# A change to a kernel

A Trainium2 kernel in raw Bass. Each change is traced through the code before it is run; then its result is given, and at the end why.

## The inputs

From the reference program:

~~~python
kernel_name = 'mk_seq_preln_d1_jaxref_r8_88c9b0'
~~~

The reference program's inputs, by name, type and shape:

~~~text
L0_attn_x: float32 [2, 512, 256]
L0_attn_W_qkv: float32 [6144, 256]
L0_attn_conv_w: float32 [6144, 4]
L0_attn_W_ab: float32 [32, 256]
L0_attn_b_ab: float32 [32]
L0_attn_W_g: float32 [2048, 256]
L0_attn_W_o: float32 [256, 2048]
L0_ffn_Wr: float32 [256, 12]
L0_ffn_br: float32 [12]
L0_ffn_w1: float32 [12, 256, 640]
L0_ffn_b1: float32 [12, 640]
L0_ffn_w2: float32 [12, 640, 256]
L0_ffn_b2: float32 [12, 256]
L0_ffn_Wp1: float32 [256, 128]
L0_ffn_bp1: float32 [128]
L0_ffn_Wp2: float32 [128, 1]
L0_ffn_bp2: float32 [1]
~~~

## The kernel

This version passes the check below. Parts that the changes do not touch are left out, as marked.

~~~python
from contextlib import ExitStack
import numpy as np
import concourse.bass as bass
from concourse import mybir
F32 = mybir.dt.float32
U32 = mybir.dt.uint32
F32R = mybir.dt.float32r
ALU = mybir.AluOpType
ACT = mybir.ActivationFunctionType
AX = mybir.AxisListType
P = 128
B, SEQ, D = 2, 512, 256
TOK = B * SEQ
NT = TOK // P
NC = SEQ // P
KD = D // P
HEADS = 16
TAPS = 4
HG = 2
GROUPS = HEADS // HG
M = HG * NT
BLK = 32
NB = P // BLK
E, TOPK, I = 12, 3, 640
# ... lines 25 to 27 left out
STREAMS = HG * B
SLOTS = NC * STREAMS
FRONT_STEPS = 7 * HG * B
SUB_STEPS = 2 * (BLK - 1)
SUB_BACK, SUB_OUT = 24, 6
SUB_FRONT = SUB_STEPS - SUB_BACK - SUB_OUT
SUB_SLOT = 4
SUB_TAPS = 7
TURN_AT = 8
def block_kernel(nc, x, wqkvg, convw, wab, bab, wo, wr, br, w1, b1, w2, b2, wp1, bp1, wp2, bp2, out):
    with ExitStack() as ctx:
# ... lines 39 to 42 left out
        bank = [ctx.enter_context(nc.psum_tensor(f"bank{i}", [P, 512], F32)) for i in range(8)]
        decay_dram = nc.dram_tensor("decay_rows", [HEADS, TOK], F32).ap()
        chunk_decay_dram = nc.dram_tensor("chunk_decay_rows", [HEADS, NT], F32).ap()
# ... lines 46 to 49 left out
        normedT = sb("normedT", [P, KD, TOK])
# ... lines 51 to 59 left out
        wab_sb = att_sb("wab_sb", [P, KD, 2 * HEADS])
# ... lines 61 to 64 left out
        chunk_decay = att_sb("chunk_decay", [P, HEADS, NT])
        qT = att_sb("qT", [P, 2, HG, TOK])
        kT = att_sb("kT", [P, 2, HG, TOK])
        gated = att_sb("gated", [P, 2, HG, TOK])
        vk = att_sb("vk", [P, 2, 2, HG, NT, P])
# ... lines 70 to 75 left out
        qk_scales = att_sb("qk_scales", [P, 2, HG, NT, 4])
        w_sb = att_sb("w_sb", [P, 2, KD, 4, P])
        cw_sb = att_sb("cw_sb", [P, 2, 3, TAPS])
        decay_bc = att_sb("decay_bc", [P, B, SEQ])
        wo_sb = att_sb("wo_sb", [P, 2, HG, D])
# ... lines 81 to 99 left out
        def matmul_parts(out, lhs, rhs, first, last):
            for i, (a, b) in enumerate(((0, 0), (0, 1), (1, 0))):
# ... lines 102 to 120 left out
        w_in = [sem("w_in_head0"), sem("w_in_head1")]
# ... lines 122 to 155 left out
                    ks_done, rhs_done, y_done, y_copied, gain_done, inner_done, inner_scaled, o_done, state_done, o_turned, o_gated,
                    wo_done, wo_added, front_step, sub_step, h_mm, h_relu, h_split, y_mm, y_acc, w_high, w_split)
        def ahead(what):
            return 4 if what is wo_added else 1
        in_x, in_small = sem("in_x"), sem("in_small")
        consts, var_ready, std_ready, normed_ready = sem("consts"), sem("var_ready"), sem("std_ready"), sem("normed_ready")
        turned, turned_sb = sem("turned"), sem("turned_sb")
        ab_ready, ab_z, ab_exp, ab_sig = sem("ab_ready"), sem("ab_z"), sem("ab_exp"), sem("ab_sig")
        rows_ready, rows_sb, decay_cols, chunk_in = sem("rows_ready"), sem("rows_sb"), sem("decay_cols"), sem("chunk_in")
        dram_rows, decay_sb = sem("dram_rows"), sem("decay_sb")
        step1 = sem("step1")
        with nc.Block() as block:
            @block.sync
            def _(sp):
# ... lines 170 to 181 stand in the diff
                nc.gpsimd.memset(ones[:, :], 1.0).then_inc(consts, 1)
                nc.gpsimd.memset(eps_col[:, :], LN_EPS).then_inc(consts, 1)
                nc.gpsimd.memset(half[:, :], 0.5).then_inc(consts, 1)
                nc.gpsimd.memset(conv_far[:, :, :], 0.0).then_inc(consts, 1)
                nc.gpsimd.memset(invT[:, :, :], 0.0).then_inc(consts, 1)
                nc.gpsimd.memset(inv_low[:, :, :], 0.0).then_inc(consts, 1)
                nc.gpsimd.memset(impulse_rows, 0.0).then_inc(consts, 1)
                pool.wait_ge(consts, 8)
                nc.gpsimd.affine_select(out=ident[:, :], in_=ident[:, :], compare_op=ALU.not_equal, fill=1.0,
                                        base=0, pattern=[[-1, P]], channel_multiplier=1).then_inc(consts, 1)
                for counted in by_group:
                    pool.sem_inc(counted, ahead(counted))
            @block.vector
            def _(dve):
# ... lines 196 to 204 left out
                for k in range(4):
                    dve.wait_ge(turned, k + 1)
                    nc.vector.tensor_copy(normedT[:, k // 2, (k % 2) * 512:(k % 2 + 1) * 512], bank[k][:, :]).then_inc(turned_sb, 1)
# ... lines 208 to 241 left out
            def _(pe):
                pe.wait_ge(consts, 9)
                pe.wait_ge(normed_ready, 1)
                for k in range(KD):
                    for n in range(NT):
                        b_no = 2 * k + n // 4
                        s = nc.tensor.transpose(bank[b_no][:, (n % 4) * P:(n % 4 + 1) * P], normed[:, n, k * P:(k + 1) * P],
# ... lines 249 to 253 left out
                for n in range(NT):
                    for k in range(KD):
                        s = nc.tensor.matmul(bank[4][:, n * 32:(n + 1) * 32], normedT[:, k, n * P:(n + 1) * P], wab_sb[:, k, :],
                                             start=k == 0, stop=k == KD - 1)
# ... lines 258 to 268 left out
        PAIRS = HG * B
        KS_SLOTS = SLOTS - STREAMS
        LAST = GROUPS - 1
# ... lines 272 to 275 left out
        def tokens(b, c=None):
            return slice(b * SEQ, (b + 1) * SEQ) if c is None else slice(b * SEQ + c * P, b * SEQ + (c + 1) * P)
        def slot(i):
            c, s_no = divmod(i, STREAMS)
            hh, b = divmod(s_no, B)
# ... lines 281 to 283 left out
        with nc.Block() as block:
            @block.sync
            def _(sp):
                def load_w(g, hh):
                    sp.dma_start(w_sb[:, hh, :, :, :], wqkvg[bass.ds(g * HG + hh, 1)].squeeze(0)).then_inc(w_in[hh], 16)
                    sp.dma_start(cw_sb[:, hh, :, :], convw[bass.ds(g * HG + hh, 1)].squeeze(0)).then_inc(w_in[hh], 16)
                def load_decay(g, hh, b):
                    sp.dma_start(decay_bc[:, b, :], decay_dram[bass.ds(g * HG + hh, 1), b * SEQ:(b + 1) * SEQ].squeeze(0)
                                 .partition_broadcast(P)).then_inc(decay_in[b], 16)
                def during_front(g, last, sub_g, back_g):
                    for p in range(PAIRS):
                        hh, b = divmod(p, B)
                        if p == 1 and sub_g is not None:
                            after_substitution(sub_g, back_g)
                        if last and hh == HG - 1:
                            break
                        until(sp, post_k, PAIRS, g, p + 1)
                        load_decay(g + (hh + 1) // HG, (hh + 1) % HG, b)
                        if b == B - 1 and not last:
                            until(sp, post_m, 2 * PAIRS, g, 2 * p + 2)
                            load_w(g + 1, hh)
# ... lines 305 to 311 left out
                def after_substitution(g, back_g):
                    until(sp, inverted, 1, g, 1)
                    sp.dma_start(invT_dram.rearrange("i m j t -> (i m) j t"), sub_inv).then_inc(inv_out, 16)
                    until(sp, inverse_t, 1, g, 1)
                    sp.dma_start(inv_dram.rearrange("i m j t -> (i m) j t"), sub_in).then_inc(inv_out, 16)
                    sp.wait_ge(inv_out, g * 32 + 32)
                    until(sp, y_done, SLOTS, back_g, 0)
                    for i in range(NB):
                        sp.dma_start(invT[i * BLK:(i + 1) * BLK, :, i * BLK:(i + 1) * BLK],
                                     invT_dram[i].rearrange("m j t -> j m t")).then_inc(inv_in, 16)
                    for i in range(2):
                        sp.dma_start(inv64[i * BLK:(i + 1) * BLK, :, i * BLK:(i + 1) * BLK],
                                     inv_dram[i].rearrange("m j t -> j m t")).then_inc(inv_in, 16)
                    sp.dma_start(inv32, inv_dram[2].rearrange("m j t -> j m t")).then_inc(inv_in, 16)
                def load_wo(g, par):
# ... lines 327 to 336 stand in the diff
                        g = it * 2 + half_no
                        parity[0] = 1 - half_no
                        load_wo(g, half_no)
                        during_front(g + 1, False, g, g)
                load_wo(LAST - 1, 0)
                during_front(LAST, True, LAST - 1, LAST - 1)
                after_substitution(LAST, LAST)
                load_wo(LAST, 1)
                sp.wait_ge(inv_in, GROUPS * 112)
            @block.tensor
            def _(pe):
                def front(g, par, back_g, merge_g):
                    def project(p, types):
                        hh, b = divmod(p, B)
                        if b == 0 and types[0] == 0:
                            pe.wait_ge(w_in[hh], g * 32 + 32)
                        for typ in types:
# ... lines 354 to 359 left out
                            for k in range(KD):
                                s = nc.tensor.matmul(bank[typ][:, :], w_sb[:, hh, k, typ, :], normedT[:, k, tokens(b)],
                                                     start=k == 0, stop=k == KD - 1)
# ... lines 363 to 377 left out
                    def chunk_products(p):
                        hh, b = divmod(p, B)
                        until(pe, silu_done, 4 * PAIRS, g, 4 * p + 2)
                        for c in range(NC):
# ... lines 382 to 384 left out
                            kk = kT[:, par, hh, tokens(b, c)]
                            nc.tensor.matmul(o[:, 0:P], kk, kk, start=True, stop=True)
                            s = nc.tensor.matmul(o[:, P:2 * P], kk, qT[:, par, hh, tokens(b, c)], start=True, stop=True)
                            if c % 2 == 1:
                                s.then_inc(products, 1)
                    def turn_k(p):
                        hh, b = divmod(p, B)
                        until(pe, sums_read, PAIRS, g, p + 1)
                        for c in range(NC):
                            s = nc.tensor.transpose(bank[4][:, c * P:(c + 1) * P], kT[:, par, hh, tokens(b, c)], ident[:, :])
# ... lines 395 to 420 left out
                def merge(g, par, stage, front_g):
# ... lines 422 to 434 left out
                    if stage == 2:
                        until(pe, silu_done, 4 * PAIRS, front_g, 4 * PAIRS, alone=True)
                        until(pe, merge_v, 5, g, 1, alone=True)
                        for m in range(M):
                            w = slice(m * BLK, (m + 1) * BLK)
# ... lines 440 to 463 left out
                def back(g, par, front_g):
                    def output_read(j):
                        if j < STREAMS:
                            until(pe, inner_scaled, SLOTS, g, j + 1)
                        else:
                            until(pe, o_done, KS_SLOTS, g, j - STREAMS + 1)
                    for i in range(SLOTS + 3):
                        if STREAMS <= i < SLOTS:
                            c, s_no, hh, b, m = slot(i)
                            until(pe, state_done, KS_SLOTS, g, i - STREAMS + 1)
                            until(pe, y_copied, SLOTS, g, i - 2)
                            nc.tensor.matmul(bank[i % 3][:, 0:P], kT[:, par, hh, tokens(b, c)], state[:, s_no, :],
                                             start=True, stop=True).then_inc(ks_done, 1)
                        if 1 <= i <= SLOTS:
# ... lines 478 to 484 left out
                            if c == 0:
                                if j >= 3:
                                    until(pe, y_copied, SLOTS, g, j - 2)
# ... lines 488 to 492 left out
                        if 2 <= i <= SLOTS + 1:
# ... lines 494 to 498 left out
                            if c > 0:
                                nc.tensor.matmul(bk[:, P:2 * P], qT[:, par, hh, tokens(b, c)], state[:, s_no, :],
                                                 start=True, stop=True)
                            until(pe, y_copied, SLOTS, g, j + 1)
# ... lines 503 to 517 left out
                    for n in range(NT):
                        for hh in range(HG):
                            s = nc.tensor.matmul(bank[n // 2][:, (n % 2) * D:(n % 2 + 1) * D], gated[:, par, hh, n * P:(n + 1) * P],
                                                 wo_sb[:, par, hh, :], start=hh == 0, stop=hh == HG - 1)
# ... lines 522 to 524 left out
                with pe.Fori(0, GROUPS // 2 - 1) as it:
                    for half_no in range(2):
                        g = it * 2 + half_no
                        front(g + 1, 1 - half_no, g, g)
                        back(g, half_no, g + 1)
                front(LAST, 1, LAST - 1, LAST - 1)
                back(LAST - 1, 0, LAST)
                until(pe, wo_added, 4, LAST, 0)
                for stage in range(5):
                    merge(LAST, 1, stage, LAST)
                back(LAST, 1, LAST)
            @block.scalar
            def _(act):
                def turn_inverse(g):
                    until(act, inverted, 1, g, 1)
                    nc.scalar.copy(sub_in, sub_inv.rearrange("p a b -> p b a")).then_inc(inverse_t, 1)
                def merge(g, stage):
# ... lines 542 to 544 left out
                    if stage == 1:
                        until(act, merge_mm, 8, g, 3)
                        nc.scalar.copy(inv64[32:64, :, 0:32], blocks_of(bank[1][32:64, :], 32)).then_inc(merge_s, 1)
# ... lines 548 to 550 left out
                    if stage == 3:
                        until(act, merge_mm, 8, g, 8)
                        nc.scalar.copy(invT[0:64, 8:16, 64:128], blocks_of(bank[0][0:64, :], 64)).then_inc(merge_s, 1)
                def front(g, par, sub_g):
                    def outer_taps(u):
                        p, typ = divmod(u, 3)
                        hh, b = divmod(p, B)
                        if b == 0 and typ == 0:
                            act.wait_ge(w_in[hh], g * 32 + 32)
                        until(act, proj_done, 4 * PAIRS, g, 4 * p + typ + 1)
                        until(act, silu_done, 4 * PAIRS, g, (u - 3) // 3 * 4 + typ + 1 if u >= 3 else 0)
                        nc.scalar.activation(conv[:, typ, :], bank[typ][:, :], ACT.Copy,
                                             scale=cw_sb[:, hh, typ, 3:4]).then_inc(far_done, 1)
                        until(act, near_done, 3 * PAIRS, g, max(u - 2, 0))
                        nc.scalar.activation(conv_far[:, typ, 3:512], bank[typ][:, 0:509], ACT.Copy,
                                             scale=cw_sb[:, hh, typ, 0:1]).then_inc(far_done, 1)
                    def silu(u):
                        p, typ = divmod(u, 3)
                        hh, b = divmod(p, B)
# ... lines 570 to 572 left out
                        dst = (qT[:, par, hh, tokens(b)], kT[:, par, hh, tokens(b)], vT[:, p % 2, :])[typ]
                        nc.scalar.activation(dst, conv[:, typ, :], ACT.Silu).then_inc(silu_done, 1)
                        if typ == 2:
                            until(act, proj_done, 4 * PAIRS, g, 4 * p + 4)
                            nc.scalar.activation(gated[:, par, hh, tokens(b)], bank[3][:, :], ACT.Silu).then_inc(silu_done, 1)
                    def square(p, qk):
                        hh, b = divmod(p, B)
                        until(act, silu_done, 4 * PAIRS, g, 4 * p + qk + 1)
                        until(act, sums_done, 2 * PAIRS, g, max(2 * (p - 1) + qk + 1, 0))
                        nc.scalar.activation(squares[:, qk, :], (qT, kT)[qk][:, par, hh, tokens(b)], ACT.Square).then_inc(squared, 1)
                    def scaled_v(p):
                        hh, b = divmod(p, B)
# ... lines 585 to 590 left out
                    for u in range(3 * PAIRS + 2):
# ... lines 592 to 600 left out
                        if u == TURN_AT and sub_g is not None:
                            turn_inverse(sub_g)
                    if sub_g is not None:
                        merge(sub_g, 0)
                        merge(sub_g, 1)
                    scaled_v(PAIRS - 1)
                    if sub_g is not None:
                        merge(sub_g, 2)
                        merge(sub_g, 3)
                def back(g, par):
                    def inner(i):
                        c, s_no, hh, b, m = slot(i)
                        until(act, inner_done, SLOTS, g, i + 1)
                        until(act, o_turned, SLOTS, g, max(i - 1, 0))
                        nc.scalar.activation(o_sb[:, i % 2, :], bank[3 + i % 2][:, 0:P], ACT.Copy,
                                             scale=qk_scales[:, par, hh, b * NC + c, 1:2]).then_inc(inner_scaled, 1)
                    for i in range(SLOTS + 1):
                        if i < SLOTS:
                            until(act, y_done, SLOTS, g, i + 1)
                            until(act, inner_done, SLOTS, g, max(i - 1, 0))
                            nc.scalar.copy(y_sb[:, i % 2, :], bank[i % 3][:, 0:P]).then_inc(y_copied, 1)
                        if i > 0:
                            inner(i - 1)
                front(0, 0, None)
                with act.Fori(0, GROUPS // 2 - 1) as it:
                    for half_no in range(2):
                        g = it * 2 + half_no
                        front(g + 1, 1 - half_no, g)
                        back(g, half_no)
                front(LAST, 1, LAST - 1)
                back(LAST - 1, 0)
                turn_inverse(LAST)
                for stage in range(4):
                    merge(LAST, stage)
                back(LAST, 1)
            @block.gpsimd
            def _(pool):
                def front(g, par):
# ... lines 639 to 647 left out
                    def impulse(p):
                        hh, b = divmod(p, B)
# ... lines 650 to 670 left out
                with pool.Fori(0, GROUPS // 2 - 1) as it:
                    for half_no in range(2):
                        front(it * 2 + (half_no + 1), 1 - half_no)
                front(LAST, 1)
            @block.vector
            def _(dve):
                def substitute(g, k):
                    s, part = divmod(k, 2)
                    rows_n, cols = s + 1, BLK - 1 - s
                    tmp = sub_tmp[0:NB * M, 0:rows_n * cols].rearrange("p (a b) -> p a b", a=rows_n)
                    rest = sub_inv[:, 0:rows_n, s + 1:BLK]
                    if k == 0:
                        dve.wait_ge(blocks_in, g * 16 + 16)
                        until(dve, cleared, 2, g, 2)
                    else:
                        until(dve, sub_step, SUB_STEPS - 1, g, k)
                    if part == 0:
                        ins = nc.vector.tensor_tensor(tmp, sub_inv[:, 0:rows_n, s:s + 1].to_broadcast([NB * M, rows_n, cols]),
                                                      sub_in[:, s:s + 1, s + 1:BLK].to_broadcast([NB * M, rows_n, cols]), ALU.mult)
                    else:
                        ins = nc.vector.tensor_tensor(rest, rest, tmp, ALU.subtract)
                    ins.then_inc(*((sub_step, 1) if k < SUB_STEPS - 1 else (inverted, 1)))
# ... lines 693 to 708 left out
                def front(g, par, sub_g):
# ... lines 710 to 714 left out
                    def inner_taps(u):
                        p, typ = divmod(u, 3)
                        hh, b = divmod(p, B)
                        until(dve, near_done, 3 * PAIRS, g, u + 1)
                        step(nc.vector.scalar_tensor_tensor(conv[:, typ, 1:512], bank[typ][:, 0:511],
                                                            cw_sb[:, hh, typ, 2:3], conv[:, typ, 1:512],
                                                            ALU.mult, ALU.add))
                        nc.vector.scalar_tensor_tensor(conv[:, typ, 2:512], bank[typ][:, 0:510],
                                                       cw_sb[:, hh, typ, 1:2], conv[:, typ, 2:512],
                                                       ALU.mult, ALU.add).then_inc(conv_done, 1)
                    def scales(p):
                        hh, b = divmod(p, B)
# ... lines 727 to 731 left out
                        nc.vector.tensor_tensor(sc[:, :, 3:4], sc[:, :, 3:4],
                                                alpha_beta[:, b * NC:(b + 1) * NC, bass.ds(g * HG + (HEADS + hh), 1)],
                                                ALU.mult).then_inc(scaled, 1)
                    def over_q(p):
                        hh, b = divmod(p, B)
# ... lines 737 to 739 left out
                        step(nc.vector.tensor_tensor(sc[:, :, 2:3], sc[:, :, 1:2],
                                                     decay_from_start[:, b * NC:(b + 1) * NC, bass.ds(g * HG + hh, 1)], ALU.mult))
                    def chunk_mats(p):
                        hh, b = divmod(p, B)
                        until(dve, impulses, PAIRS, g, p + 1)
                        dve.wait_ge(decay_in[b], g * (16 * HG) + 16 * (hh + 1))
                        step(nc.vector.tensor_tensor_scan(decayed[:, :, :].rearrange("p c t -> p (c t)"), decay_bc[:, b, :],
                                                          decayed[:, :, :].rearrange("p c t -> p (c t)"), 0.0, ALU.mult, ALU.add))
                        for c2 in range(2):
                            until(dve, products, 2 * PAIRS, g, 2 * p + c2 + 1)
                            m = hh * NT + b * NC + 2 * c2
                            nc.vector.tensor_tensor(masks[:, par, m:m + 2, :, :],
                                                    bank[6 + c2][:, :].rearrange("p (c a t) -> p c a t", c=2, a=2),
                                                    decayed[:, 2 * c2:2 * c2 + 2, :].unsqueeze(2).to_broadcast([P, 2, 2, P]),
                                                    ALU.mult).then_inc(post_m, 1)
                        until(dve, turned_k, PAIRS, g, p + 1)
                        nc.vector.tensor_tensor(vk[:, par, 1, hh, b * NC:(b + 1) * NC, :],
                                                bank[4][:, :].rearrange("p (c e) -> p c e", c=NC),
                                                decayed[:, :, P - 1:P].to_broadcast([P, NC, P]), ALU.mult).then_inc(post_k, 1)
                    def substitute_some(place):
                        if sub_g is not None and place < SUB_TAPS:
                            for k in range(SUB_STEPS - SUB_FRONT + place * SUB_FRONT // SUB_TAPS,
                                           SUB_STEPS - SUB_FRONT + (place + 1) * SUB_FRONT // SUB_TAPS):
                                substitute(sub_g, k)
                    for p in range(PAIRS):
                        inner_taps(3 * p)
                        substitute_some(3 * p)
                        if p > 0:
                            scales(p - 1)
                        inner_taps(3 * p + 1)
                        substitute_some(3 * p + 1)
                        inner_taps(3 * p + 2)
                        substitute_some(3 * p + 2)
                        if p > 0:
                            chunk_mats(p - 1)
                            over_q(p - 1)
                    p = PAIRS - 1
                    merging = sub_g is not None
                    if merging:
                        merge(sub_g, 0)
                    scales(p)
# ... lines 781 to 794 stand in the diff
                        until(dve, ks_done, KS_SLOTS, g, i - STREAMS + 1)
                        until(dve, y_done, SLOTS, g, i - 1)
                        nc.vector.scalar_tensor_tensor(rhs_sb[:, i % 2, :], bank[i % 3][:, 0:P],
                                                       neg_decay[:, n, bass.ds(g * HG + hh, 1)], vk[:, par, 0, hh, n, :],
                                                       ALU.mult, ALU.add).then_inc(rhs_done, 1)
                    def gain(i):
                        c, s_no, hh, b, m = slot(i)
                        until(dve, gain_done, KS_SLOTS, g, i + 1)
                        if c == 0:
                            nc.vector.tensor_copy(state[:, s_no, :], bank[5][:, 0:P]).then_inc(state_done, 1)
                        else:
                            nc.vector.scalar_tensor_tensor(state[:, s_no, :], state[:, s_no, :],
                                                           chunk_decay[:, bass.ds(g * HG + hh, 1), b * NC + c], bank[5][:, 0:P],
                                                           ALU.mult, ALU.add).then_inc(state_done, 1)
                    def outputs(i):
                        c, s_no, hh, b, m = slot(i)
                        until(dve, inner_scaled, SLOTS, g, i + 1)
                        nc.vector.scalar_tensor_tensor(o_sb[:, i % 2, :], bank[3 + i % 2][:, P:2 * P],
                                                       qk_scales[:, par, hh, b * NC + c, 2:3], o_sb[:, i % 2, :],
                                                       ALU.mult, ALU.add).then_inc(o_done, 1)
                    def gate(c):
                        until(dve, o_turned, SLOTS, g, 4 * c + 4)
                        v = gated[:, par, :, :].rearrange("p h (b t) -> p h b t", b=B)[:, :, :, c * P:(c + 1) * P]
                        nc.vector.tensor_tensor(v, v, bank[6 + c % 2][:, :].rearrange("p (h b t) -> p h b t", h=HG, b=B),
                                                ALU.mult).then_inc(o_gated, 1)
                    for i in range(SLOTS + 3):
                        if STREAMS <= i < SLOTS:
                            right_side(i)
                        if 2 <= i < KS_SLOTS + 2:
                            gain(i - 2)
                        if STREAMS + 2 <= i <= SLOTS + 1:
                            outputs(i - 2)
# ... lines 827 to 857 stand in the diff
        acc = moe_sb("acc", [P, NT, D])
        normed_x = moe_sb("normed_x", [P, NT, D])
        w1_raw, w2_raw = ([moe_sb(f"{w}_raw{par}", shape) for par in range(2)] for w, shape in (("w1", [P, KD, I]), ("w2", [P, KI, D])))
        w1_sb, w2_sb = ([[moe_sb(f"{w}_{part}{par}", shape, F32R) for part in ("high", "low")] for par in range(2)]
                        for w, shape in (("w1", [P, KD, I]), ("w2", [P, KI, D])))
        hT = [[moe_sb(f"hT_{part}{par}", [P, KI, SEQ], F32R) for part in ("high", "low")] for par in range(2)]
        h_raw = moe_sb("h_raw", [P, 4, SEQ])
        x_parts = [moe_sb(f"x_{part}", [P, KD, TOK], F32R) for part in ("high", "low")]
        wr_sb, br_sb = moe_sb("wr_sb", [P, KD, E]), moe_sb("br_sb", [P, E])
        b1_sb, b2_sb = moe_sb("b1_sb", [P, E, KI]), moe_sb("b2_sb", [P, D])
        wp1_sb, bp1_sb, wp2_sb, bp2_sb = moe_sb("wp1_sb", [P, KD, P]), moe_sb("bp1_sb", [P, 1]), moe_sb("wp2_sb", [P, 1]), moe_sb("bp2_sb", [P, 1])
        wp2_bc = moe_sb("wp2_bc", [P, P])
        expert_no = moe_sb("expert_no", [P, E])
        logits, probs = moe_sb("logits", [P, NT, E]), moe_sb("probs", [P, NT, E])
# ... lines 872 to 879 left out
        token_wT = moe_sb("token_wT", [P, TOK])
        pooled, hidden, phi = moe_sb("pooled", [P, 2 * KD]), moe_sb("hidden", [P, B]), moe_sb("phi", [P, B])
        e_small = sem("e_small")
        w1_in, w2_in = [sem("w1_in_even"), sem("w1_in_odd")], [sem("w2_in_even"), sem("w2_in_odd")]
        var3, std3, normed3, turned3, turned_sb3 = sem("var3"), sem("std3"), sem("normed3"), sem("turned3"), sem("turned_sb3")
        logits_ready, shifted, exped, top_shift, top_exp = sem("logits_ready"), sem("shifted"), sem("exped"), sem("top_shift"), sem("top_exp")
        picks, pick_sums, weights_ready, wT_ready, wT_sb = sem("picks"), sem("pick_sums"), sem("weights_ready"), sem("wT_ready"), sem("wT_sb")
        bias_mm, bias_sb = sem("bias_mm"), sem("bias_sb")
        expert_no_ready = sem("expert_no_ready")
        x_high, x_split = sem("x_high"), sem("x_split")
        pool_mm, pool_sb, hid_mm, hid_sb, phi_mm, phi_z, phi_exp = (sem("pool_mm"), sem("pool_sb"), sem("hid_mm"), sem("hid_sb"),
                                                                    sem("phi_mm"), sem("phi_z"), sem("phi_exp"))
        final, stored = sem("final"), sem("stored")
        step3 = sem("step3")
# ... lines 894 to 899 stand in the diff
                def load_expert(pair, par):
                    e = pair * 2 + par
                    until(sp, w_split, 2, e - 1, -1)
                    sp.dma_start(w1_raw[par], w1[bass.ds(e, 1)].squeeze(0).rearrange("(k p) i -> p k i", p=P)).then_inc(w1_in[par], 16)
                    until(sp, w_split, 2, e - 1, 0)
                    sp.dma_start(w2_raw[par], w2[bass.ds(e, 1)].squeeze(0).rearrange("(k p) d -> p k d", p=P)).then_inc(w2_in[par], 16)
                small_loads = [(wr_sb, wr), (br_sb, br.partition_broadcast(P)), (b1_sb, b1), (b2_sb[0:E, :], b2),
                               (wp1_sb, wp1), (bp1_sb, bp1), (wp2_sb, wp2), (bp2_sb, bp2.partition_broadcast(P))]
                for i, (dst, src) in enumerate(small_loads):
                    sp.dma_start(dst, src).then_inc(e_small, 16)
                    if i == 2:
                        load_expert(0, 0)
                load_expert(0, 1)
                with sp.Fori(1, E // 2) as pair:
                    for par in range(2):
                        load_expert(pair, par)
                sp.wait_ge(final, NT)
                sp.dma_start(out.rearrange("(n p) d -> p n d", p=P), resid[:, :, :]).then_inc(stored, 16)
                sp.wait_ge(stored, 16)
            @block.gpsimd
            def _(pool):
                def high_parts(pair, par):
                    until(pool, h_mm, 2 * H_PER, pair * 2 + par - 1, 0, alone=True)
                    wait_alone(pool, w1_in[par], pair * 16 + 16)
                    nc.gpsimd.tensor_copy(w1_sb[par][0], w1_raw[par]).then_inc(w_high, 1)
                    until(pool, y_mm, 2 * Y_PER, pair * 2 + par - 1, 0, alone=True)
                    wait_alone(pool, w2_in[par], pair * 16 + 16)
                    nc.gpsimd.tensor_copy(w2_sb[par][0], w2_raw[par]).then_inc(w_high, 1)
                nc.gpsimd.iota(expert_no, pattern=[[1, E]], base=0, channel_multiplier=0,
# ... lines 929 to 939 stand in the diff
                high_parts(0, 1)
                with pool.Fori(1, E // 2) as pair:
                    for par in range(2):
                        high_parts(pair, par)
            @block.scalar
# ... lines 945 to 953 stand in the diff
                nc.scalar.activation(top_w, top_w, ACT.Exp).then_inc(top_exp, 1)
                def hidden_units(pair, q):
                    for k in range(KI):
                        until(act, h_split, PAIR_UNITS * H_PER, pair, max(q * H_PER + k - 3, 0), alone=True)
                        until(act, h_mm, PAIR_UNITS * H_PER, pair, q * H_PER + k + 1, alone=True)
                        nc.scalar.activation(h_raw[:, (q * KI + k) % 4, :], bank[(q * KI + k) % 4][:, :], ACT.Relu,
                                             bias=b1_sb[:, bass.ds(pair * 2 + q // 2, 1), k])
                        nc.scalar.activation(hT[q % 2][0][:, k, :], bank[(q * KI + k) % 4][:, :], ACT.Relu,
                                             bias=b1_sb[:, bass.ds(pair * 2 + q // 2, 1), k]).then_inc(h_relu, 1)
                act.wait_ge(e_small, 128)
                with act.Fori(0, E // 2) as pair:
                    for q in range(PAIR_UNITS):
                        hidden_units(pair, q)
                act.wait_ge(phi_z, 1)
                nc.scalar.activation(phi, phi, ACT.Exp, scale=-1.0).then_inc(phi_exp, 1)
            @block.tensor
            def _(pe):
                def first_product(pair, q):
                    until(pe, w_split, 4, pair, 2 * (q // 2) + 1)
                    for k in range(KI):
                        until(pe, h_relu, PAIR_UNITS * H_PER, pair, max(q * H_PER + k - 3, 0))
                        for kd in range(KD):
                            s = matmul_parts(bank[(q * KI + k) % 4][:, :], [w[:, kd, k * P:(k + 1) * P] for w in w1_sb[q // 2]],
                                             [x[:, kd, tokens(q % 2)] for x in x_parts], kd == 0, kd == KD - 1)
                        s.then_inc(h_mm, 1)
                def second_product(pair, q):
                    until(pe, w_split, 4, pair, 2 * (q // 2) + 2)
                    until(pe, h_split, PAIR_UNITS * H_PER, pair, (q + 1) * H_PER)
                    for n in range(NC):
                        until(pe, y_acc, PAIR_UNITS * Y_PER, pair, max(q * Y_PER + n - 3, 0))
                        for k in range(KI):
                            s = matmul_parts(bank[4 + n][:, 0:D], [h[:, k, n * P:(n + 1) * P] for h in hT[q % 2]],
# ... lines 986 to 994 stand in the diff
                            s.then_inc(turned3, 1)
                pe.wait_ge(turned_sb3, 4)
                pe.wait_ge(e_small, 128)
                for n in range(NT):
                    for k in range(KD):
# ... lines 1000 to 1009 stand in the diff
                    s = nc.tensor.transpose(bank[6 + n // 4][0:E, (n % 4) * P:(n % 4 + 1) * P], token_w[:, n, :], ident[:, :])
                s.then_inc(wT_ready, 1)
                pe.wait_ge(wT_sb, 1)
                for n in range(NT):
                    s = nc.tensor.matmul(bank[4 + n // 2][:, (n % 2) * D:(n % 2 + 1) * D], token_wT[0:E, n * P:(n + 1) * P], b2_sb[0:E, :],
                                         start=True, stop=True)
                    if n % 2:
                        s.then_inc(bias_mm, 1)
                pe.wait_ge(bias_sb, 4)
                with pe.Fori(0, LAST_PAIR) as pair:
                    for q in range(PAIR_UNITS):
                        second_product(pair, q)
                        first_product(pair + (q + 2) // PAIR_UNITS, (q + 2) % PAIR_UNITS)
                for q in range(PAIR_UNITS):
# ... lines 1024 to 1027 left out
                for k in range(KD):
                    for b in range(B):
                        for c in range(NC):
                            s = nc.tensor.matmul(bank[0][:, k * B + b:k * B + b + 1], acc[:, b * NC + c, k * P:(k + 1) * P], ones[:, 0:1],
# ... lines 1032 to 1034 left out
                for k in range(KD):
                    s = nc.tensor.matmul(bank[1][:, 0:B], wp1_sb[:, k, :], pooled[:, k * B:(k + 1) * B], start=k == 0, stop=k == KD - 1)
                s.then_inc(hid_mm, 1)
                pe.wait_ge(hid_sb, 1)
                nc.tensor.matmul(bank[2][:, 0:B], wp2_bc, hidden, start=True, stop=True).then_inc(phi_mm, 1)
            @block.vector
            def _(dve):
# ... lines 1042 to 1049 left out
                        until(dve, h_relu, PAIR_UNITS * H_PER, pair, q * H_PER + k + 1)
                        low_part(hT[q % 2][1][:, k, :], h_raw[:, (q * KI + k) % 4, :], hT[q % 2][0][:, k, :]).then_inc(h_split, 1)
                def accumulate(pair, q):
                    for n in range(NC):
                        done = q * Y_PER + n
                        until(dve, y_mm, PAIR_UNITS * Y_PER, pair, done + 1)
                        until(dve, y_acc, PAIR_UNITS * Y_PER, pair, max(done - NT + 1, 0))
                        row = (q % 2) * NC + n
                        nc.vector.scalar_tensor_tensor(acc[:, row, :], bank[4 + n][:, 0:D],
                                                       token_w[:, row, bass.ds(pair * 2 + q // 2, 1)], acc[:, row, :],
                                                       ALU.mult, ALU.add).then_inc(y_acc, 1)
                def step(ins):
                    count[0] += 1
                    ins.then_inc(step3, 1)
                    dve.wait_ge(step3, count[0])
# ... lines 1065 to 1073 stand in the diff
                dve.wait_ge(logits_ready, 1)
                step(nc.vector.tensor_tensor(logits, bank[4][:, 0:NT * E].rearrange("p (n e) -> p n e", n=NT),
                                             br_sb.unsqueeze(1).to_broadcast([P, NT, E]), ALU.add))
                step(nc.vector.tensor_reduce(row_max, logits, AX.X, ALU.max))
                nc.vector.tensor_tensor(logits, logits, row_max.unsqueeze(2).to_broadcast([P, NT, E]), ALU.subtract).then_inc(shifted, 1)
                dve.wait_ge(exped, 1)
                step(nc.vector.tensor_reduce(row_sum, probs, AX.X, ALU.add))
                step(nc.vector.reciprocal(row_inv, row_sum))
                step(nc.vector.tensor_tensor(probs, probs, row_inv.unsqueeze(2).to_broadcast([P, NT, E]), ALU.mult))
                for n in range(NT):
                    s = nc.vector.max(top8[:, n, :], probs[:, n, :])
                step(s)
                for n in range(NT):
                    s = nc.vector.max_index(top_idx[:, n, :], top8[:, n, :], probs[:, n, :])
                step(s)
# ... lines 1089 to 1135 left out
                nc.vector.tensor_scalar(pooled, bank[0][:, 0:2 * KD], 1.0 / SEQ, None, ALU.mult).then_inc(pool_sb, 1)
                dve.wait_ge(hid_mm, 1)
                nc.vector.tensor_scalar(hidden, bank[1][:, 0:B], bp1_sb, 0.0, ALU.add, ALU.max).then_inc(hid_sb, 1)
                dve.wait_ge(phi_mm, 1)
                nc.vector.tensor_scalar(phi, bank[2][:, 0:B], bp2_sb, None, ALU.add).then_inc(phi_z, 1)
# ... lines 1141 to 1148 left out
def kernel(**inputs):
# ... lines 1150 to 1152 left out
    def halves(w):
        return w.reshape(KD, P, -1).transpose(1, 0, 2)
# ... lines 1155 to 1158 left out
    arrays = {
        "x": a["attn_x"].reshape(TOK, D),
        "wqkvg": wall.transpose(1, 3, 0, 2).reshape(HEADS, KD, P, 4, P).transpose(0, 2, 1, 3, 4),
        "convw": a["attn_conv_w"].reshape(3, HEADS, P, TAPS).transpose(1, 2, 0, 3),
# ... lines 1163 to 1184 left out
    return r.results[0]["out_y"].reshape(B, SEQ, D)
~~~

## The check

Each version is built for the chip and then run in the instruction-level simulator with its race detector on. The run must end, and the outputs must be finite and agree with the reference within bounds. A version can fail by a data race, a semaphore race, a deadlock, NaN or inf, wrong values, a read of memory that it has not written, or a refusal by the build. The simulator fills memory that was never written with NaN and refuses most reads of bytes that still belong to an earlier tile.

## Change 1, to the kernel above

~~~diff
--- before.py
+++ after.py
@@ -170,12 +170,13 @@
                 sp.dma_start(resid[:, :, :], x.rearrange("(n p) d -> p n d", p=P)).then_inc(in_x, 16)
                 sp.dma_start(wab_sb[:, :, :], wab).then_inc(in_small, 16)
                 sp.dma_start(bab_sb[:, :], bab.partition_broadcast(P)).then_inc(in_small, 16)
+                for hh in range(HG):
+                    sp.dma_start(w_sb[:, hh, :, :, :], wqkvg[hh]).then_inc(w_in[hh], 16)
+                    sp.dma_start(cw_sb[:, hh, :, :], convw[hh]).then_inc(w_in[hh], 16)
                 sp.wait_ge(rows_sb, 3)
                 sp.dma_start(decay_dram, reset_rows).then_inc(dram_rows, 16)
                 sp.dma_start(chunk_decay_dram, chunk_end_rows).then_inc(dram_rows, 16)
                 sp.wait_ge(dram_rows, 32)
-                sp.dma_start(chunk_decay[:, :, :], chunk_decay_dram.partition_broadcast(P)).then_inc(chunk_in, 16)
-                sp.wait_ge(chunk_in, 16)
             @block.gpsimd
             def _(pool):
                 nc.gpsimd.memset(ident[:, :], 0.0).then_inc(consts, 1)
@@ -327,10 +328,9 @@
                     until(sp, wo_added, 4, g, 0)
                     sp.dma_start(wo_sb[:, par, :, :], wo[bass.ds(g * HG, HG)].rearrange("h e d -> e h d")).then_inc(wo_in, 16)
                 parity = [0]
-                load_w(0, 0)
                 load_decay(0, 0, 0)
                 load_decay(0, 0, 1)
-                load_w(0, 1)
+                sp.dma_start(chunk_decay[:, :, :], chunk_decay_dram.partition_broadcast(P)).then_inc(chunk_in, 16)
                 during_front(0, False, None, 0)
                 with sp.Fori(0, GROUPS // 2 - 1) as it:
                     for half_no in range(2):
@@ -781,14 +781,14 @@
                     if merging:
                         merge(sub_g, 1)
                         merge(sub_g, 2)
-                    chunk_mats(p)
                     if merging:
                         merge(sub_g, 3)
+                    chunk_mats(p)
                     over_q(p)
                     if merging:
                         merge(sub_g, 4)
                     assert count[0] == FRONT_STEPS, count[0]
-                def back(g, par, sub_g):
+                def back(g, par, sub_g, among):
                     def right_side(i):
                         c, s_no, hh, b, m = slot(i)
                         n = b * NC + c
@@ -827,31 +827,30 @@
                         if i >= 6 and (i - 6) % 4 == 0:
                             gate((i - 6) // 4)
                         if sub_g is not None and SUB_SLOT <= i < SLOTS:
-                            for k in range((i - SUB_SLOT) * SUB_BACK // (SLOTS - SUB_SLOT),
-                                           (i - SUB_SLOT + 1) * SUB_BACK // (SLOTS - SUB_SLOT)):
+                            for k in range((i - SUB_SLOT) * among // (SLOTS - SUB_SLOT),
+                                           (i - SUB_SLOT + 1) * among // (SLOTS - SUB_SLOT)):
                                 substitute(sub_g, k)
                     for q in range(4):
                         until(dve, wo_done, 4, g, q + 1)
                         nc.vector.tensor_tensor(resid[:, 2 * q:2 * q + 2, :], resid[:, 2 * q:2 * q + 2, :],
                                                 bank[q][:, :].rearrange("p (n d) -> p n d", n=2), ALU.add).then_inc(wo_added, 1)
                     if sub_g is not None:
-                        for k in range(SUB_BACK, SUB_BACK + SUB_OUT):
+                        for k in range(among, min(among + SUB_OUT, SUB_STEPS)):
                             substitute(sub_g, k)
                 front(0, 0, None)
+                dve.wait_ge(chunk_in, 16)
                 for k in range(SUB_STEPS - SUB_FRONT):
                     substitute(0, k)
                 with dve.Fori(0, GROUPS // 2 - 1) as it:
                     for half_no in range(2):
                         g = it * 2 + half_no
                         front(g + 1, 1 - half_no, g)
-                        back(g, half_no, g + 1)
+                        back(g, half_no, g + 1, SUB_BACK)
                 front(LAST, 1, LAST - 1)
-                back(LAST - 1, 0, LAST)
-                for k in range(SUB_STEPS - SUB_FRONT, SUB_STEPS):
-                    substitute(LAST, k)
+                back(LAST - 1, 0, LAST, SUB_STEPS)
                 for stage in range(5):
                     merge(LAST, stage)
-                back(LAST, 1, None)
+                back(LAST, 1, None, 0)
         attention_memory.close()
         def moe_sb(name, shape, dt=F32):
             return sb(name, shape, dt)[tuple(slice(None) for _ in shape)]
@@ -894,6 +893,7 @@
         UNITS, PAIR_UNITS = 2 * E, 4
         H_PER, Y_PER = KI, NC
         LAST_PAIR = E // 2 - 1
+        BATCH_THEN_HALF = [(b, k) for b in range(B) for k in range(KD)]
         with nc.Block() as block:
             @block.sync
             def _(sp):
@@ -929,11 +929,10 @@
                                allow_small_or_imprecise_dtypes=True).then_inc(expert_no_ready, 1)
                 pool.wait_ge(w1_in[0], 16)
                 nc.gpsimd.tensor_copy(w1_sb[0][0], w1_raw[0]).then_inc(w_high, 1)
-                for k in range(4):
-                    w = slice((k % 2) * 512, (k % 2 + 1) * 512)
-                    pool.wait_ge(turned_sb3, k + 1)
-                    pool.wait_ge(x_high, k + 1)
-                    nc.gpsimd.tensor_tensor(x_parts[1][:, k // 2, w], normedT[:, k // 2, w], x_parts[0][:, k // 2, w],
+                for i, (b, k) in enumerate(BATCH_THEN_HALF):
+                    pool.wait_ge(turned_sb3, i + 1)
+                    pool.wait_ge(x_high, i + 1)
+                    nc.gpsimd.tensor_tensor(x_parts[1][:, k, tokens(b)], normedT[:, k, tokens(b)], x_parts[0][:, k, tokens(b)],
                                             ALU.subtract).then_inc(x_split, 1)
                 pool.wait_ge(w2_in[0], 16)
                 nc.gpsimd.tensor_copy(w2_sb[0][0], w2_raw[0]).then_inc(w_high, 1)
@@ -945,9 +944,9 @@
             def _(act):
                 act.wait_ge(var3, 1)
                 nc.scalar.activation(rstd[:, :].unsqueeze(2), mean_var[:, :, 1:2], ACT.Sqrt, bias=eps_col[:, :]).then_inc(std3, 1)
-                for k in range(4):
-                    act.wait_ge(turned_sb3, k + 1)
-                    nc.scalar.copy(x_parts[0][:, k // 2, (k % 2) * 512:(k % 2 + 1) * 512], bank[k][:, :]).then_inc(x_high, 1)
+                for i, (b, k) in enumerate(BATCH_THEN_HALF):
+                    act.wait_ge(turned_sb3, i + 1)
+                    nc.scalar.copy(x_parts[0][:, k, tokens(b)], bank[2 * k + b][:, :]).then_inc(x_high, 1)
                 act.wait_ge(shifted, 1)
                 nc.scalar.activation(probs, logits, ACT.Exp).then_inc(exped, 1)
                 act.wait_ge(top_shift, 1)
@@ -986,9 +985,9 @@
                                              [w[:, k, :] for w in w2_sb[q // 2]], k == 0, k == KI - 1)
                         s.then_inc(y_mm, 1)
                 pe.wait_ge(normed3, 1)
-                for k in range(KD):
-                    for n in range(NT):
-                        b_no = 2 * k + n // 4
+                for b, k in BATCH_THEN_HALF:
+                    for n in range(b * NC, (b + 1) * NC):
+                        b_no = 2 * k + b
                         s = nc.tensor.transpose(bank[b_no][:, (n % 4) * P:(n % 4 + 1) * P], normed_x[:, n, k * P:(k + 1) * P],
                                                 ident[:, :])
                         if n % 4 == 3:
@@ -1000,10 +999,12 @@
                         s = nc.tensor.matmul(bank[4][:, n * E:(n + 1) * E], normedT[:, k, n * P:(n + 1) * P], wr_sb[:, k, :],
                                              start=k == 0, stop=k == KD - 1)
                 s.then_inc(logits_ready, 1)
-                pe.wait_ge(x_split, 4)
+                pe.wait_ge(x_split, 2)
+                pe.wait_ge(x_high, 4)
                 first_product(0, 0)
                 pe.wait_ge(picks, 1)
                 nc.tensor.matmul(bank[5][:, 0:2 * E], ones[:, :], pick_sum, start=True, stop=True).then_inc(pick_sums, 1)
+                pe.wait_ge(x_split, 4)
                 first_product(0, 1)
                 pe.wait_ge(weights_ready, 1)
                 for n in range(NT):
@@ -1065,9 +1066,9 @@
                 layernorm(dve, step).then_inc(var3, 1)
                 dve.wait_ge(std3, 1)
                 apply_norm(dve, step, normed_x).then_inc(normed3, 1)
-                for k in range(4):
-                    dve.wait_ge(turned3, k + 1)
-                    nc.vector.tensor_copy(normedT[:, k // 2, (k % 2) * 512:(k % 2 + 1) * 512], bank[k][:, :]).then_inc(turned_sb3, 1)
+                for i, (b, k) in enumerate(BATCH_THEN_HALF):
+                    dve.wait_ge(turned3, i + 1)
+                    nc.vector.tensor_copy(normedT[:, k, tokens(b)], bank[2 * k + b][:, :]).then_inc(turned_sb3, 1)
                 weights(0, 0, 0)
                 dve.wait_ge(e_small, 128)
                 nc.vector.tensor_copy(wp2_bc, wp2_sb.to_broadcast([P, P]))
~~~

### Trace

1. Hunks in order.
 - Hunk 1: SP loads `w_sb` and `cw_sb` for heads 0 and 1 in the first block, on `w_in[0]` and `w_in[1]`; the `chunk_decay` load and its wait leave that block.
 - Hunk 2: second-block SP drops `load_w(0, 0)` and `load_w(0, 1)` and gains the `chunk_decay` load on `chunk_in`.
 - Hunk 3: VectorE runs `merge(sub_g, 3)` before the last `chunk_mats(p)`; `back` gains `among`.
 - Hunk 4: the substitution ranges use `among`; `dve.wait_ge(chunk_in, 16)` is added; the last group's 62 steps move into `back(LAST - 1, ...)`.
 - Hunks 5 to 10: `BATCH_THEN_HALF` reorders transposes, copies and splits (`turned3`, `turned_sb3`, `x_high`, `x_split`, banks 0 to 3); the PE wait on `x_split` is divided.

2. Weight loads. Two DMAs per head each add 16 to `w_in[hh]`, so group 0 contributes 32, as `load_w(0, hh)` did. PE and ScalarE wait `w_in[hh], g * 32 + 32`, which is 32 at g = 0 and 64 at g = 1. Can a partial count pass? Each DMA adds 16 in total, so 32 needs both complete; the Trainium skill's DMA page says only the full count means landed, and 32 is the full count here. The next `load_w(g + 1, hh)` follows `until(sp, post_m, ...)`, unchanged. `wqkvg[hh]` has the shape of `wqkvg[bass.ds(...)].squeeze(0)`. The semaphores are created at the line for `w_in`, ahead of the first block.

3. Do the early loads overwrite bytes the first block uses? `w_sb` and `cw_sb` have their own `att_sb` calls, before both blocks. The definitions of `normed`, `reset_rows`, `chunk_end_rows` and `impulse_rows` are left out, so whether any of them is a view of `w_sb` is not printed. No printed line makes one such a view.

4. `chunk_decay`. SP still executes `sp.wait_ge(dram_rows, 32)` in the first block, so both DRAM arrays have landed before the second block reads them; `load_decay(0, 0, b)` rests on the same wait. The new load adds 16 to `chunk_in` once, and nothing else printed increments it. The printed reader is `gain(i)` for c > 0, in VectorE `back`. `dve.wait_ge(chunk_in, 16)` stands after `front(0, 0, None)` and ahead of the Fori, so every `back` follows it. SP issues the DMA before `during_front`, with no wait in front of it, so VectorE cannot starve on it.

5. `merge(sub_g, 3)` before `chunk_mats(3)`. Question: does any party to merge 3 need `post_m` or `post_k` of pair 3, which now come later on VectorE? ScalarE runs merges 0 and 1, then `scaled_v(PAIRS - 1)`, then 2 and 3; printed merge copies read `bank[1]` and `bank[0]`. The `scales(p)` call still precedes the merges. PE stage 2 waits `silu_done` and `merge_v`, neither from `chunk_mats`. The products of pair 3 sit in banks 6 and 7 and the turned k in bank 4, apart from the printed merge banks. SP reaches `after_substitution` at p == 1, so `inv_in` depends on pairs up to 1 only. The tail of the PE front, the rest of PE merge and VectorE merge are left out; no printed wait closes a cycle.

6. Does the swap disturb counts? `step` calls are the same in number; `chunk_mats` and `over_q` keep their relative order, so the `assert count[0] == FRONT_STEPS` total stays. `chunk_mats` still waits `impulses`, `decay_in[b]`, `products` and `turned_k` itself. `post_k` for p = 3 reaches SP later, and SP gates the next group's loads on it, with everything behind them in its stream.

7. Substitution ranges. SLOTS = 4 * 4 = 16, SUB_SLOT = 4, so 12 places. With among = 24, i = 4 gives k 0 and 1, and i = 15 gives 22 and 23; then `range(24, min(30, 62))` gives 24 to 29; the front supplies 30 to 61. These equal the former steps. With among = 62: i = 4 gives range(0, 5), i = 9 gives range(25, 31), i = 15 gives range(56, 62); the trailing range(62, 62) is empty. All 62 steps run once and k = 61 increments `inverted`. Each k > 0 waits `sub_step` for k, so the read of `tmp` follows its write.

8. Does finishing `inverted` for LAST earlier break anything? k = 0 was already at i = 4, so `blocks_in` and `cleared` are needed no sooner. On SP, `after_substitution(LAST, LAST)` may start during `back(LAST - 1)`. Its first DMA writes `invT_dram`. The earlier reads of `invT_dram` belong to LAST - 1's `inv_in` loads, whose results are merged in `front(LAST, 1, LAST - 1)`, ahead of this `back` on VectorE (the exact `inv_in` wait is left out). It then waits `inverse_t`, which ScalarE gives after its `back(LAST - 1, 0)`. Writes to `invT` and `inv64` also wait `until(sp, y_done, SLOTS, back_g, 0)` with back_g = LAST, meaning all earlier y products. So `invT` is not replaced under the running `back`. `sub_in` is overwritten by `turn_inverse(LAST)` only after `inverted`, when every substitution read is over. `load_wo(LAST - 1, 0)` and the `blocks_in` load for LAST are issued ahead of `after_substitution(LAST, LAST)`, so `back(LAST - 1)` is not held by SP's waits there.

9. `back(LAST, 1, None, 0)`: both uses of `among` sit under `sub_g is not None`, so 0 is never used. The Fori call passes SUB_BACK; all four arguments match the new signature.

10. Transpose order. `BATCH_THEN_HALF` is (0,0), (0,1), (1,0), (1,1); `2 * k + b` gives banks 0, 2, 1, 3. PE writes n = 0..3 for b = 0 and 4..7 for b = 1, incrementing `turned3` at n % 4 == 3, four times. VectorE copies the same bank in the same order to `normedT[:, k, tokens(b)]`; `tokens(0)` is 0:512 and `tokens(1)` 512:1024, the old slices. ScalarE waits `turned_sb3` i + 1 before reading that bank, so VectorE has left it; VectorE's next bank differs. PE's next transposes use another bank too. No bank collision.

11. Pool waits `turned_sb3` and `x_high` at i + 1 and subtracts the matching slice. All three operands are SBUF, legal for GpSimd.

12. `pe.wait_ge(x_split, 2)`: which bytes does `first_product(0, 0)` read? `x[:, kd, tokens(0)]` for kd 0 and 1, high and low: entries 0 and 1. Pool's second increment covers them. It also writes banks 0 to 3, while ScalarE might still be reading banks 1 and 3; `pe.wait_ge(x_high, 4)` closes that, and `turned_sb3` 4 was awaited earlier for VectorE.

13. `first_product(0, 1)` reads `tokens(1)`, entries 2 and 3, after `pe.wait_ge(x_split, 4)`. Could that wait hang? Pool needs only `w1_in[0]`, `turned_sb3` and `x_high`, all ahead of PE's later products. k = 4 of `first_product(0, 0)` needs `h_relu` 1, from ScalarE after `top_shift`; the printed path to that goes through `logits_ready`, already issued, and not through `pick_sums`. Later pairs run after `x_split` 4.

14. Weighing: no fault found on a printed line. The riskiest new access is `first_product(0, 0)` writing banks 1 and 3 before the second batch is split, closed by `pe.wait_ge(x_high, 4)`. What remains is unseen: a view over `w_sb` in the first block, and the hidden merge waits on PE and VectorE. The forecast is that the version passes.

Verdict before the run: it passes the check (chance of passing: 84 in 100).

### Result

The version passed the check.

## Why change 1 passed

A near version failed with a data race:

~~~text
PsumBankConflict: PSUM bank conflict (core 0): PE WRITE(bank1) and the earlier Activation READ(bank1) both use PSUM bank 1, partitions 0-31, and nothing orders them: the earlier instruction is Activation instruction #814 and engine PE is only synchronized with Activation instructions through #813.
Prior Instruction I-7143 : ACT TensorCopy wait:S[turned_sb3]>=3 out=[dt.float32r@x_high_set+512:[[2048, 128], [1, 512]]] in=[dt.float32@bank1_set:[[512, 128], [1, 512]]]  update:S[x_high]++1
[cut]
~~~

From that version to this one:

~~~diff
--- before.py
+++ after.py
@@ -1001,4 +1001,5 @@
                 s.then_inc(logits_ready, 1)
                 pe.wait_ge(x_split, 2)
+                pe.wait_ge(x_high, 4)
                 first_product(0, 0)
                 pe.wait_ge(picks, 1)
~~~

The easiest place to break is the divided PE wait. Formerly `pe.wait_ge(x_split, 4)` stood before `first_product(0, 0)`. Pool waits `x_high` for the same entry before each `x_split` increment, so that count also implied all four ScalarE bank copies. Now `pe.wait_ge(x_split, 2)` implies only `x_high` 2, the copies from banks 0 and 2. Yet `first_product(0, 0)` writes `bank[(q * KI + k) % 4]`, which reaches banks 1 and 3, and the `h_relu` wait asks for 0 until k = 4. `pe.wait_ge(x_high, 4)` restores the order; `turned_sb3` 4 already covers VectorE's reads.

The near version lacks only that line. Its message names ScalarE's bank 1 copy, waiting `S[turned_sb3]>=3` and so the third entry, against a PE write of bank 1, with PE synchronized only through #813. #813 is likely the bank 2 copy, and the write likely belongs to k = 1.

The deciding rule is in the message: two engines using one PSUM bank on the same partitions must be ordered. The Trainium skill's PSUM page agrees, stating that hardware does not arbitrate such accesses. The operand bytes are safe separately: `tokens(0)` needs entries 0 and 1 only. Chip behaviour was not run.

The trace in hindsight. The forecast was right. Step 12 decided it, naming banks 1 and 3 and the `x_high` wait.

Step 1, "the last group's 62 steps move", is false: 32 move (30 to 61); `back` already ran 30, as step 7 implies. Step 5, "`inv_in` depends on pairs up to 1 only", is false: `inverted` comes at place 6, in pair 2 of VectorE's front. That still precedes `chunk_mats(3)`. Step 5 also says that `scales(p)` "still precedes the merges", which is false for the first: `merge(sub_g, 0)` stands ahead of `scales(p)`, and only merges 1 to 4 follow it.

Steps 3, 5 and 8 leaned on left-out lines (views, merge bodies, the `inv_in` wait); step 13's path to `top_shift` is also partly left out. The pass settles those doubts for the simulator only.

To carry over. When a wait is split so that a consumer starts after half of a producer's work, check which PSUM bank reads the full count had also ordered, and keep a wait for those the consumer will overwrite.
